# A change to a kernel

A Trainium2 kernel in raw Bass. Each change is traced through the code before it is run; then its result is given, and at the end why.

## The inputs

From the reference program:

~~~python
kernel_name = 'mk_metaformer_d1_conv_nchw128_r2_5d9802'
~~~

The reference program's inputs, by name, type and shape:

~~~text
x: float32 [4, 64, 32, 32]
L0_conv_wq: float32 [64, 64]
L0_conv_wk: float32 [64, 64]
L0_conv_wv: float32 [64, 64]
L0_conv_rel_x: float32 [4, 7]
L0_conv_rel_y: float32 [4, 7]
L0_ffn_ffn_w1: float32 [33, 19, 64, 256]
L0_ffn_ffn_b1: float32 [33, 19, 256]
L0_ffn_ffn_w2: float32 [33, 19, 256, 64]
L0_ffn_ffn_b2: float32 [33, 19, 64]
L0_ffn_wq: float32 [33, 19, 64, 64]
L0_ffn_wk: float32 [33, 19, 64, 64]
L0_ffn_wv: float32 [33, 19, 64, 64]
L0_ffn_wo: float32 [33, 19, 64, 64]
L0_ffn_attn_mask: bool [33, 19]
L0_ffn_ffn_mask: bool [33, 19]
~~~

## The kernel

This version passes the check below. Parts that the changes do not touch are left out, as marked.

~~~python
from contextlib import ExitStack
import concourse.bass as bass
from concourse import mybir
F32 = mybir.dt.float32
F32R = mybir.dt.float32r
I32 = mybir.dt.int32
U32 = mybir.dt.uint32
U8 = mybir.dt.uint8
ALU = mybir.AluOpType
ACT = mybir.ActivationFunctionType
X = mybir.AxisListType.X
P = 128
C = 64
HH, WW = 32, 32
NPOS = HH * WW
COLS = 2 * NPOS
KS, PAD = 7, 3
HP, WP = HH + 2 * PAD, WW + 2 * PAD
BR, BC = 8, 16
KR, KC = BR + KS - 1, BC + KS - 1
NKEY = KR * KC
NCH, CH = 3, 103
NPAIR = 16
XROW, YROW = 64, 96
TX, TY = 32 + KC - 1, 32 + KR - 1
NB, NOPS, HID = 33, 19, 256
NTILE = 16
NT = 2 * NTILE
NKC = NPOS // P
SCALE = float(C) ** -0.5
LN_C_EPS, LN_T_EPS = 1e-6, 1e-5
GBANK = (2, 6, 7, 6)
BBANK = (4, 5, 6, 7)
W2COLS = 2 * C + 2 + 1
def build(nc, x, w_qk, w_q, w_v, bias_tables, key_onehot, masks, ident, mean_mat, spread_mat, iotas,
          attn_mask, ffn_mask, attn_pack, ffn_w1, ffn_pack, out):
    with ExitStack() as ctx:
        def sb(name, shape, dt=F32):
            return ctx.enter_context(nc.sbuf_tensor(name, shape, dt))
        def sem(name):
            return ctx.enter_context(nc.semaphore(name))
        ps = ctx.enter_context(nc.psum_tensor("ps", [P, 8, 512], F32))
        eye = sb("eye", [P, P])
        mean_w = sb("mean_w", [P, P + 2 * 32])
        centre_w = sb("centre_w", [P, P])
        spread_w = sb("spread_w", [P, 2, P])
        idle_in = sb("idle_in", [P, 512])
        masks_xy = sb("masks_xy", [P, WW])
        wqk = sb("wqk", [P, P])
        wq_nat = sb("wq_nat", [C, C])
        wv_bd = sb("wv_bd", [P, P])
        rel_tab = sb("rel_tab", [C, TX + TY])
        tabs = sb("tabs", [P, (KC + KR) * 2 * 32])
        gx = tabs[:, 0:KC * 64].rearrange("p (s a r) -> p s a r", a=2, r=32)
        gy = tabs[:, KC * 64:(KC + KR) * 64].rearrange("p (s a r) -> p s a r", a=2, r=32)
        osum = tabs[:, 0:COLS]
        eps_c = sb("eps_c", [P, 2])
        ones_c = sb("ones_c", [P, 1])
        spare = sb("spare", [P, 1])
        x2 = sb("x2", [P, 2, HH, WW])
        xc = sb("xc", [P, COLS])
        sq = sb("sq", [P, COLS])
        h2 = sb("h2", [P, COLS])
        arena = sb("arena", [P, 2 * 2 * NKC * 512])
        n_q, n_k, n_v = 4 * NPOS, 4 * HP * WP, 2 * HP * WP
        q_aug = arena[:, 0:n_q].rearrange("p (a h w) -> p a h w", a=4, w=WW)
        k_aug = arena[:, n_q:n_q + n_k].rearrange("p (a h w) -> p a h w", a=4, w=WP)
        v_pad = arena[:, n_q + n_k:n_q + n_k + n_v].rearrange("p (a h w) -> p a h w", a=2, w=WP)
        prt = arena.rearrange("p (a b c q) -> p a b c q", a=2, b=2, c=NKC)
        q_st = sb("q_st", [P, 2, 2, BR * BC])
        v_st = sb("v_st", [P, 2, NCH * CH])
        v_key = sb("v_key", [P, 2, NCH, P])
        prob = sb("prob", [P, 2, 2, NCH * CH])
        prob_t = sb("prob_t", [P, 2, 2, NCH, P])
        negmax = sb("negmax", [P, 2, 2])
        rowsum = sb("rowsum", [P, 2, 2])
        rinv = sb("rinv", [P, 2, 2])
        masks8 = sb("masks8", [NOPS, 2, NB], U8)
        kinds = sb("kinds", [NOPS, 2, NB])
        iota = sb("iota", [NOPS, NB])
        ahead = sb("ahead", [NOPS, 2, 2 * NB])
        ahead_i = sb("ahead_i", [NOPS, NB + 1], I32)
        table = sb("table", [1, NOPS * (NB + 1)], I32)
        top8 = sb("top8", [1, 8])
        idx8 = sb("idx8", [1, 8], U32)
        wa = sb("wa", [C, 4, C])
        qk_bd = sb("qk_bd", [P, P])
        vo_bd = sb("vo_bd", [P, P])
        h_st = sb("h_st", [P, 2, 2, 2, NPOS], F32R)
        g_st = sb("g_st", [P, 2, 2, NPOS], F32R)
        h_f, g_f = h_st.bitcast(F32), g_st.bitcast(F32)
        vk = sb("vk", [P, 2, NKC, P])
        pr = sb("pr", [P, 2, NPOS])
        w1d = sb("w1d", [P, HID])
        w1_hi = sb("w1_hi", [P, HID], F32R)
        w1_st = sb("w1_st", [P, HID], F32R)
        w2p = sb("w2p", [P, W2COLS])
        hid = xc.rearrange("p (a b) -> p a b", a=4)
        hid2 = sq.rearrange("p (a b) -> p a b", a=4)
        next_steps = nc.dram_tensor("next_steps", (NOPS, NB + 1), I32, kind="Internal").ap()
        names = """x0_loaded x1_loaded eye_loaded w_loaded c_loaded m_loaded t_loaded tabs_zeroed mean_loaded s_loaded zeroed w_zeroed eps_set
            idle_set centre_ready centred centre_copied squared var_ready std_ready normed tab_ready tab_copied qk_ready q_copied
            k_copied v_ready v_copied bias_ready bias_added q_staged v_staged scores_ready
            negmax_ready exp_done rinv_ready probs_ready probs_turned pt_copied v_turned
            vk_copied pv_done mixed spread_ready row_turned dve_step op_max decided passed
            info_read section_done ffn_done table_ready table_spilled table_loaded
            inv_ready aw_loaded fw_loaded fold_ready fold_a fold_d g_ready g_high g_low
            vo_ready vo_copied s_ready s_negmax s_exp s_rinv s_prob s_turned s_pt s_pv
            a_stored w1_act w1_dve high_low_act high_low_dve hid_ready relu_act relu_dve
            hid_down z_ready summed stored""".split()
        S = {n: sem(n) for n in names}
        x_parts = [[x[2 * h + b2] for h in range(2)] for b2 in range(2)]
        o_parts = [[out[2 * h + b2].rearrange("c r w -> c (r w)") for h in range(2)] for b2 in range(2)]
        x2f = x2.rearrange("p a h w -> p (a h w)")
        block = ctx.enter_context(nc.Block())
        readers = 5
        def routing(eng):
            name = eng.engine.name
            op, entry, step, cur, last, stride, am, fm, n_att, n_ffn, event = (
                eng.alloc_register(f"{name}_{k}")
                for k in "op entry step cur last stride am fm n_att n_ffn event".split())
            for reg in (n_att, n_ffn, event, cur):
                eng.reg_mov(reg, 0)
            def sections():
                return eng.snap(n_att, min_val=0, max_val=NB) + eng.snap(n_ffn, min_val=0, max_val=NB)
            def load_next():
                eng.wait_ge(S["table_loaded"], 16)
                eng.wait_ge(S["decided"], sections() + 1)
                eng.sem_inc(S["passed"], 1)
                eng.load(op, idx8[0:1, 0:1])
                at = (eng.snap(op, min_val=0, max_val=NOPS - 1) * (NB + 1)
                      + eng.snap(cur, min_val=0, max_val=NB))
                eng.load(entry, table[0:1, bass.ds(at, 1)])
                eng.sem_inc(S["info_read"], 1)
                eng.reg_alu(step, entry, 2, op=ALU.arith_shift_right)
# ... lines 136 to 139 left out
            def run_event(attention, feed_forward):
                def section(mask, work, done):
                    with eng.If(eng.snap(mask, min_val=0, max_val=2) > 0):
                        work(eng.snap(n_att, min_val=0, max_val=NB),
                             eng.snap(n_ffn, min_val=0, max_val=NB),
                             eng.snap(event, min_val=0, max_val=NB),
                             eng.snap(eng.snap(step, min_val=0, max_val=NB - 1) * NOPS
                                      + eng.snap(op, min_val=0, max_val=NOPS - 1)))
                        eng.reg_add(done, done, 1)
                section(am, attention, n_att)
# ... lines 150 to 152 left out
            def run(attention, feed_forward):
                eng.reg_mov(last, step)
                with eng.Fori(step, NB, stride):
                    run_event(attention, feed_forward)
                    eng.reg_alu(stride, step, last, op=ALU.subtract)
                    eng.reg_mov(last, step)
            return load_next, run, sections
        @block.sync
        def _(sp):
# ... lines 162 to 174 left out
            for b in range(4):
                sp.dma_start(k_aug[C:P, b, :, :], key_onehot).then_inc(S["c_loaded"], 16)
            sp.wait_ge(S["table_ready"], 1)
            sp.dma_start(next_steps, ahead_i[:]).then_inc(S["table_spilled"], 16)
            sp.wait_ge(S["table_spilled"], 16)
            sp.dma_start(table[:], next_steps.rearrange("p n -> (p n)").unsqueeze(0)
                         ).then_inc(S["table_loaded"], 16)
            def attention(a, f, ev, row):
                sp.wait_ge(S["fold_d"], a + 1)
                sp.dma_start(wa[:], attn_pack[bass.ds(row, 1)].rearrange("o c k d -> (o c) k d")
                             ).then_inc(S["aw_loaded"], 16)
            def feed_forward(a, f, ev, row):
                sp.wait_ge(S["ffn_done"], f + 1)
                for h in range(2):
                    sp.dma_start(w1d[C * h:C * h + C, :],
                                 ffn_w1[bass.ds(row, 1)].rearrange("o c k -> (o c) k")
                                 ).then_inc(S["fw_loaded"], 16)
                sp.dma_start(w2p[:], ffn_pack[bass.ds(row, 1)].rearrange("o p k -> (o p) k")
                             ).then_inc(S["fw_loaded"], 16)
            load_next, run, sections = routing(sp)
            load_next()
            run(attention, feed_forward)
            base = sp.snap(4 * sp.snap(sections()))
            for j in range(4):
                sp.wait_ge(S["summed"], base + j + 1)
                sp.sem_inc(S["passed"], 1)
                for h in range(2):
                    sp.dma_start(o_parts[j // 2][h][:, (j % 2) * 512:(j % 2) * 512 + 512],
                                 osum[C * h:C * h + C, j * 512:j * 512 + 512]).then_inc(S["stored"], 16)
            sp.wait_ge(S["stored"], 16 * 8)
        @block.gpsimd
        def _(pool):
            nc.gpsimd.memset(ones_c[:], 1.0)
            nc.gpsimd.memset(wv_bd[:], 0.0).then_inc(S["w_zeroed"], 1)
            nc.gpsimd.memset(gx[:], 0.0)
            nc.gpsimd.memset(gy[:], 0.0).then_inc(S["tabs_zeroed"], 1)
            nc.gpsimd.memset(k_aug[0:C], 0.0)
            nc.gpsimd.memset(v_pad[:], 0.0)
            nc.gpsimd.memset(v_st[:], 0.0)
            nc.gpsimd.memset(prob[:], 0.0)
            nc.gpsimd.memset(qk_bd[:], 0.0)
            nc.gpsimd.memset(vo_bd[:], 0.0).then_inc(S["zeroed"], 1)
            def stage(b2, hb, xb, p, early=False):
                if early:
                    if xb == 0:
                        pool.wait_ge(S["q_copied"], 8)
                        pool.wait_ge(S["v_copied"], 4)
                    pool.wait_ge(S["bias_added"], 6 + 4 * xb)
                else:
                    pool.wait_ge(S["scores_ready"], p - 1)
                for h in range(2):
                    src = q_aug[:, bass.ds(2 * h + b2, 1), bass.ds(BR * hb, BR), BC * xb:BC * xb + BC]
                    ins = nc.gpsimd.tensor_tensor(
                        q_st[:, xb, h, :].rearrange("p (a r c) -> p a r c", a=1, c=BC), src,
                        ones_c[:].unsqueeze(2).unsqueeze(3).broadcast_to([P, 1, BR, BC]), ALU.mult)
                ins.then_inc(S["q_staged"], 1)
                if not early:
                    pool.wait_ge(S["v_turned"], p - 1)
                src = v_pad[:, bass.ds(b2, 1), bass.ds(BR * hb, KR), BC * xb:BC * xb + KC]
                nc.gpsimd.tensor_tensor(
                    v_st[:, xb, 0:NKEY].rearrange("p (a r c) -> p a r c", a=1, c=KC), src,
                    ones_c[:].unsqueeze(2).unsqueeze(3).broadcast_to([P, 1, KR, KC]), ALU.mult
                    ).then_inc(S["v_staged"], 1)
            for xb in range(2):
                stage(0, 0, xb, xb, early=True)
            pool.wait_ge(S["bias_added"], 12)
            for xb in range(2):
                stage(0, 1, xb, 2 + xb)
            pool.wait_ge(S["bias_added"], 16)
            with pool.Fori(2, 8) as r:
                b2 = pool.snap(r // 4)
                hb = pool.snap(r % 4)
                for xb in range(2):
                    stage(b2, hb, xb, 2 * r + xb)
            def add_up(j):
                s = slice(j * 512, j * 512 + 512)
                nc.gpsimd.tensor_tensor(osum[:, s], x2f[:, s], h2[:, s], ALU.add
                                        ).then_inc(S["summed"], 1)
            load_next, run, sections = routing(pool)
            load_next()
            for j in range(4):
                pool.wait_ge(S["normed"], 4 + j + 1)
                add_up(j)
            def attention(a, f, ev, row):
                for j in range(4):
                    pool.wait_ge(S["a_stored"], 4 * a + j + 1)
                    pool.sem_inc(S["passed"], 1)
                    add_up(j)
            def feed_forward(a, f, ev, row):
                for j in range(4):
                    pool.wait_ge(S["z_ready"], 4 * f + j + 1)
                    pool.sem_inc(S["passed"], 1)
                    add_up(j)
            run(attention, feed_forward)
        @block.tensor
        def _(pe):
            def centre(j):
                nc.tensor.matmul(ps[:, j, :], centre_w[:], x2f[:, j * 512:j * 512 + 512],
                                 start=True, stop=True).then_inc(S["centred"], 1)
            def variance(k, j):
                pe.wait_ge(S["squared"], 4 * k + j + 1)
                if j >= 2:
                    pe.wait_ge(S["normed"], 4 * k + j - 1)
                for s in range(4):
                    mm = nc.tensor.matmul(ps[32 * s:32 * s + 32, 4 + 2 * (j % 2), 0:P], mean_w[:, P:P + 32],
                                          sq[:, j * 512 + P * s:j * 512 + P * s + P], start=True, stop=True)
                mm.then_inc(S["var_ready"], 1)
            def spread(k, j):
                pe.wait_ge(S["inv_ready"], 4 * k + j + 1)
                for odd in range(2):
                    for r in range(2):
                        mm = nc.tensor.matmul(ps[:, 4 + 2 * (j % 2) + r, P * odd:P * odd + P],
                                              spread_w[C * r:C * r + C, odd, :],
                                              sq[C * r:C * r + C, j * 512:j * 512 + P], start=True, stop=True)
                mm.then_inc(S["spread_ready"], 1)
# ... lines 290 to 317 left out
            def queries_keys(j):
                pe.wait_ge(S["normed"], j + 1)
                for h in range(2):
                    if j >= 2:
                        pe.wait_ge(S["k_copied"], 2 * (j - 2) + h + 1)
                    nc.tensor.matmul(ps[:, 2 * (j % 2) + h, :], wqk[C * h:C * h + C, :],
                                     h2[C * h:C * h + C, j * 512:j * 512 + 512],
                                     start=True, stop=True).then_inc(S["qk_ready"], 1)
            def conv_values(j):
                pe.wait_ge(S["k_copied"], j + 5)
                nc.tensor.matmul(ps[:, j, :], wv_bd[:], h2[:, j * 512:j * 512 + 512],
                                 start=True, stop=True).then_inc(S["v_ready"], 1)
            h4 = h2.rearrange("p (a h w) -> p a h w", a=2, w=WW)
            def biases(k):
                for w in range(8 * k, 8 * k + 8):
                    cols = slice(w % 8 * 64, w % 8 * 64 + 64)
                    nc.tensor.matmul(ps[0:C, BBANK[k], cols],
                                     gx[:, (-w) % KC, :, :].rearrange("p a r -> p (a r)"),
                                     h4[:, :, :, w], start=True, stop=True)
                    mm = nc.tensor.matmul(ps[C:P, BBANK[k], cols],
                                          gy[:, (-w) % KR, :, :].rearrange("p a r -> p (a r)"),
                                          h4[:, :, w, :], start=True, stop=True)
                mm.then_inc(S["bias_ready"], 1)
            queries_keys(0)
            queries_keys(1)
            pe.wait_ge(S["normed"], 4)
            biases(0)
            biases(1)
            queries_keys(2)
            biases(2)
            queries_keys(3)
            biases(3)
            for j in range(4):
                conv_values(j)
            def scores(b2, hb, xb, p, early=False):
                pe.wait_ge(S["q_staged"], p + 1)
                if not early:
                    pe.wait_ge(S["exp_done"], p - 1)
                for h in range(2):
                    mm = nc.tensor.matmul(
                        ps[:, 2 * xb + h, 0:NKEY], q_st[:, xb, h, :],
                        k_aug[:, bass.ds(2 * h + b2, 1), bass.ds(BR * hb, KR), BC * xb:BC * xb + KC],
                        start=True, stop=True)
                mm.then_inc(S["scores_ready"], 1)
            def turn_values(pp, p, first=False):
                pe.wait_ge(S["v_staged"], p + 1)
                if not first:
                    pe.wait_ge(S["vk_copied"], p)
                for c in range(NCH):
                    mm = nc.tensor.transpose(ps[0:CH, 6, c * P:c * P + P],
                                             v_st[:, pp, c * CH:c * CH + CH], eye[:])
                mm.then_inc(S["v_turned"], 1)
            def turn_probs(pp, p, first=False):
                pe.wait_ge(S["probs_ready"], p + 1)
                if not first:
                    pe.wait_ge(S["pt_copied"], p)
                for h in range(2):
                    for c in range(NCH):
                        mm = nc.tensor.transpose(ps[0:CH, 4 + h, c * P:c * P + P],
                                                 prob[:, pp, h, c * CH:c * CH + CH], eye[:])
                mm.then_inc(S["probs_turned"], 1)
            def mix(pp, p, first=False):
                pe.wait_ge(S["pt_copied"], p + 1)
                pe.wait_ge(S["vk_copied"], p + 1)
                if not first:
                    pe.wait_ge(S["mixed"], p)
                for c in range(NCH):
                    for h in range(2):
                        mm = nc.tensor.matmul(ps[C * h:C * h + C, 7, 0:P],
                                              v_key[0:CH, pp, c, C * h:C * h + C],
                                              prob_t[0:CH, pp, h, c, :],
                                              start=(c == 0), stop=(c == NCH - 1))
                mm.then_inc(S["pv_done"], 1)
            pe.wait_ge(S["c_loaded"], 16 * 5)
            scores(0, 0, 0, 0, early=True)
            scores(0, 0, 1, 1, early=True)
            pe.wait_ge(S["bias_added"], 12)
            turn_probs(0, 0, first=True)
            pe.wait_ge(S["bias_added"], 16)
            turn_values(0, 0, first=True)
            def rest_of_first(b2, hb):
                scores(b2, hb, 0, 2)
                turn_values(1, 1)
                mix(0, 0, first=True)
                turn_probs(1, 1)
                scores(b2, hb, 1, 3)
                turn_values(0, 2)
                mix(1, 1)
            rest_of_first(0, 1)
            with pe.Fori(2, 8) as r:
                b2 = pe.snap(r // 4)
                hb = pe.snap(r % 4)
                for xb in range(2):
                    p = 2 * r + xb - 2
                    turn_probs(xb, p)
                    scores(b2, hb, xb, p + 2)
                    turn_values(1 - xb, p + 1)
                    mix(xb, p)
            def turn_row(bank, src=h2):
                nc.tensor.transpose(ps[0:1, bank, 0:P], src[:, 0:1], eye[:]).then_inc(S["row_turned"], 1)
            turn_probs(0, 14)
            turn_row(1, x2f)
            turn_values(1, 15)
            centre(0)
            mix(0, 14)
            turn_probs(1, 15)
            pe.wait_ge(S["decided"], 1)
            centre(1)
            centre(2)
            mix(1, 15)
            variance(1, 0)
            pe.wait_ge(S["mixed"], NPAIR)
            centre(3)
            variance(1, 1)
            spread(1, 0)
            spread(1, 1)
            variance(1, 2)
# ... lines 435 to 439 left out
            def attention(a, f, ev, row):
# ... lines 441 to 448 left out
                mm.then_inc(S["fold_ready"], 1)
                base = pe.snap(NT * a)
                parts = pe.snap(16 * pe.snap(a + f))
                def queries(b2, c):
                    if (b2, c) == (1, 1):
                        pe.wait_ge(S["g_low"], 8 * a + 4)
                    s0 = b2 * NPOS + c * 512
                    nc.tensor.matmul(ps[:, GBANK[2 * b2 + c], :], qk_bd[:], h2[:, s0:s0 + 512],
                                     start=True, stop=True).then_inc(S["g_ready"], 1)
                def values(b2, chunks, bank):
                    for i, c in enumerate(chunks):
                        s0 = b2 * NPOS + c * P
                        mm = nc.tensor.matmul(ps[:, bank + i // 4, (i % 4) * P:(i % 4) * P + P],
                                              h2[:, s0:s0 + P], vo_bd[:], start=True, stop=True)
                    mm.then_inc(S["vo_ready"], 1)
# ... lines 464 to 477 left out
                def tile_turn(n):
                    pe.wait_ge(S["s_prob"], base + n + 1)
                    if n == 0:
                        pe.wait_ge(S["vo_copied"], 3 * a + 1)
                    else:
                        pe.wait_ge(S["s_pt"], base + n)
                    for c in range(NKC):
                        mm = nc.tensor.transpose(ps[:, 4 + c // 4, (c % 4) * P:(c % 4) * P + P],
                                                 pr[:, n % 2, c * P:c * P + P], eye[:])
                    mm.then_inc(S["s_turned"], 1)
# ... lines 488 to 541 left out
            def feed_forward(a, f, ev, row):
                pe.wait_ge(S["normed"], 8)
                pe.wait_ge(S["w1_act"], f + 1)
                pe.wait_ge(S["w1_dve"], 2 * f + 2)
                parts = pe.snap(16 * pe.snap(a + f))
                def up(t):
                    b2, s0 = t // 2, t % 2 * 512
# ... lines 549 to 559 left out
                def down(t):
                    pe.wait_ge(S["relu_act"], 8 * f + 2 * t + 2)
                    pe.wait_ge(S["relu_dve"], 8 * f + 2 * t + 2)
                    src = hid if t % 2 == 0 else hid2
                    for c in range(2):
                        for h in range(2):
                            mm = nc.tensor.matmul(ps[C * h:C * h + C, 4 + t % 3, :],
                                                  w2p[:, c * C:c * C + C], src[:, 2 * h + c, :],
                                                  start=(c == 0), stop=(c == 1))
                    mm.then_inc(S["hid_down"], 1)
# ... lines 570 to 582 left out
        def _(act):
            def load_table(func):
                nc.scalar.activation(spare[:, 0:1], eps_c[:, 0:1], func)
            def square(k, j):
                act.wait_ge(S["centred"], 4 * k + j + 1)
                nc.scalar.activation(sq[:, j * 512:j * 512 + 512], ps[:, j, :],
                                     ACT.Square).then_inc(S["squared"], 1)
                nc.scalar.copy(xc[:, j * 512:j * 512 + 512], ps[:, j, :]).then_inc(S["centre_copied"], 1)
            def root(k, j):
                act.wait_ge(S["var_ready"], 4 * k + j + 1)
                nc.scalar.activation(sq[:, j * 512:j * 512 + P], ps[:, 4 + 2 * (j % 2), 0:P], ACT.Sqrt,
                                     bias=eps_c[:, k:k + 1]).then_inc(S["std_ready"], 1)
# ... lines 595 to 605 left out
            act.wait_ge(S["tab_ready"], 1)
            for h in range(2):
                for tab, at, n in ((gx, 0, KC), (gy, TX, KR)):
                    src = ps[C * h:C * h + C, 7, at:at + 1]
                    shifted = bass.AP(tensor=src.tensor, offset=src.offset,
                                      ap=[list(src.ap[0]), [1, n], [1, 32]])
                    nc.scalar.copy(tab[C * h:C * h + C, :, h, :], shifted
                                   ).then_inc(S["tab_copied"], 1)
            square(0, 0)
            square(0, 1)
            root(0, 0)
            square(0, 2)
            root(0, 1)
            square(0, 3)
            root(0, 2)
            root(0, 3)
            act.wait_ge(S["zeroed"], 1)
            for j in range(4):
                for h in range(2):
                    act.wait_ge(S["qk_ready"], 2 * j + h + 1)
                    r0 = 16 * (j % 2)
                    nc.scalar.copy(q_aug[0:C, 2 * h + j // 2, r0:r0 + 16, :],
                                   ps[0:C, 2 * (j % 2) + h, :].rearrange("p (r w) -> p r w", w=WW)
                                   ).then_inc(S["q_copied"], 1)
                    nc.scalar.copy(k_aug[0:C, 2 * h + j // 2, PAD + r0:PAD + r0 + 16, PAD:PAD + WW],
                                   ps[C:P, 2 * (j % 2) + h, :].rearrange("p (r w) -> p r w", w=WW)
                                   ).then_inc(S["k_copied"], 1)
            for j in range(4):
                act.wait_ge(S["v_ready"], j + 1)
                r0 = PAD + 16 * (j % 2)
                nc.scalar.copy(v_pad[:, j // 2, r0:r0 + 16, PAD:PAD + WW],
                               ps[:, j, :].rearrange("p (r w) -> p r w", w=WW)
                               ).then_inc(S["v_copied"], 1)
            def exps(pp, p, early=False):
                act.wait_ge(S["negmax_ready"], p + 1)
                if not early:
                    act.wait_ge(S["probs_turned"], p - 1)
                for h in range(2):
                    ins = nc.scalar.activation(prob[:, pp, h, 0:NKEY], ps[:, 2 * pp + h, 0:NKEY],
                                               ACT.Exp, bias=negmax[:, pp, h:h + 1],
                                               accum_out=rowsum[:, pp, h:h + 1])
                ins.then_inc(S["exp_done"], 1)
            def copy_turned(pp, p, early=False):
                act.wait_ge(S["probs_turned"], p + 1)
                if not early:
                    act.wait_ge(S["pv_done"], p - 1)
                for h in range(2):
                    ins = nc.scalar.copy(prob_t[0:CH, pp, h, :, :],
                                         ps[0:CH, 4 + h, 0:NCH * P].rearrange("p (c q) -> p c q", c=NCH))
                ins.then_inc(S["pt_copied"], 1)
            exps(0, 0, early=True)
            exps(1, 1, early=True)
            for pp in range(2):
                copy_turned(pp, pp, early=True)
                exps(pp, pp + 2)
            with act.Fori(1, 7) as r:
                for pp in range(2):
                    copy_turned(pp, 2 * r + pp)
# ... lines 664 to 676 left out
            def high(t, h):
                rows = slice(C * h, C * h + C)
                nc.scalar.copy(h_st[rows, t // 2, h, 0, t % 2 * 512:t % 2 * 512 + 512],
                               h2[rows, t * 512:t * 512 + 512]).then_inc(S["high_low_act"], 1)
            def low(parts, t, h):
                act.wait_ge(S["high_low_dve"], parts + 4 * t + 2 + 2 * h)
                s = slice(t % 2 * 512, t % 2 * 512 + 512)
                nc.scalar.copy(h_st[C * (1 - h):C * (1 - h) + C, t // 2, h, 1, s],
                               h_f[C * h:C * h + C, t // 2, h, 1, s]).then_inc(S["high_low_act"], 1)
            load_next, run, sections = routing(act)
# ... lines 687 to 693 left out
            def attention(a, f, ev, row):
                base = act.snap(NT * a)
                parts = act.snap(16 * act.snap(a + f))
                def query_high(b2, c, h):
                    act.wait_ge(S["g_ready"], 4 * a + 2 * b2 + c + 1)
                    nc.scalar.copy(g_st[C * h:C * h + C, b2, h, c * 512:c * 512 + 512],
                                   ps[C * h:C * h + C, GBANK[2 * b2 + c], :]
                                   ).then_inc(S["g_high"], 1)
                def copy_values(i, b2, c0, bank, banks):
                    act.wait_ge(S["vo_ready"], 3 * a + i + 1)
                    nc.scalar.copy(vk[:, b2, c0:c0 + 4 * banks, :],
                                   ps[:, bank:bank + banks, :].rearrange("p b (c d) -> p (b c) d", c=4)
                                   ).then_inc(S["vo_copied"], 1)
                def exps(n):
                    act.wait_ge(S["s_negmax"], base + n + 1)
                    if n >= 2:
                        act.wait_ge(S["s_turned"], base + n - 1)
                    nc.scalar.activation(pr[:, n % 2, :], ps[:, 2 * (n % 2):2 * (n % 2) + 2, :],
                                         ACT.Exp, bias=negmax[:, 0, n % 2:n % 2 + 1],
                                         accum_out=rowsum[:, 0, n % 2:n % 2 + 1]
                                         ).then_inc(S["s_exp"], 1)
                act.wait_ge(S["fold_ready"], a + 1)
                for h in range(2):
                    ins = nc.scalar.mul(qk_bd[C * h:C * h + C, C * h:C * h + C],
                                        ps[C * h:C * h + C, 0, 0:C], SCALE)
                ins.then_inc(S["fold_a"], 1)
                query_high(0, 0, 0)
                query_high(0, 0, 1)
                exps(0)
                copy_values(0, 0, 0, 4, 2)
                def next_high(t, h):
                    act.wait_ge(S["a_stored"], 4 * a + t + 1)
                    high(t, h)
# ... lines 727 to 739 left out
                for n in range(NT):
# ... lines 741 to 745 left out
                    q0 = (n // 2 % 4) * P
                    nc.scalar.copy(prt[:, n // 8 % 2, n % 2, :, q0:q0 + P],
                                   ps[:, 4:6, :].rearrange("p b (c q) -> p (b c) q", c=4)
                                   ).then_inc(S["s_pt"], 1)
                    if n in between:
                        between[n]()
            def feed_forward(a, f, ev, row):
                act.wait_ge(S["normed"], 8)
                act.wait_ge(S["fw_loaded"], 48 * (f + 1))
                nc.scalar.copy(w1_st[0:C, :], w1d[0:C, :]).then_inc(S["w1_act"], 1)
                parts = act.snap(16 * act.snap(a + f))
                def relu(t, h):
                    dst = hid if t % 2 == 0 else hid2
                    act.wait_ge(S["hid_ready"], 8 * f + 2 * t + h + 1)
                    if t >= 2:
                        act.wait_ge(S["hid_down"], 4 * f + t - 1)
                    nc.scalar.activation(dst[:, 2 * h, :], ps[:, 2 * h, :], ACT.Relu,
                                         bias=w2p[:, 2 * C:2 * C + 1]).then_inc(S["relu_act"], 1)
                for t in range(2):
# ... lines 765 to 782 left out
        def _(dve):
# ... lines 784 to 791 left out
            def make_table():
                steps = [0]
                def step(ins):
                    steps[0] += 1
                    ins.then_inc(S["dve_step"], 1)
                    dve.wait_ge(S["dve_step"], steps[0])
                dve.wait_ge(S["m_loaded"], 48)
                step(nc.vector.memset(ahead[:], 4.0 * NB))
                step(nc.vector.tensor_copy(kinds[:], masks8[:]))
                step(nc.vector.scalar_tensor_tensor(kinds[:, 0, :], kinds[:, 1, :], 2.0, kinds[:, 0, :],
                                                    ALU.mult, ALU.add))
                step(nc.vector.tensor_scalar(kinds[:, 1, :], kinds[:, 0, :], 0.0, 4.0 * NB,
                                             ALU.is_equal, ALU.mult))
                step(nc.vector.tensor_tensor(kinds[:, 0, :], kinds[:, 0, :], iota[:], ALU.add))
                step(nc.vector.tensor_tensor(ahead[:, 0, 0:NB], kinds[:, 0, :], kinds[:, 1, :], ALU.max))
                by, at = 1, 0
                while by < NB:
                    step(nc.vector.tensor_tensor(ahead[:, 1 - at, 0:NB], ahead[:, at, 0:NB],
                                                 ahead[:, at, by:by + NB], ALU.min))
                    by, at = 2 * by, 1 - at
                nc.vector.tensor_copy(ahead_i[:], ahead[:, at, 0:NB + 1]).then_inc(S["table_ready"], 1)
            def inverse(k, j):
                rstd = sq[:, j * 512:j * 512 + P]
                dve.wait_ge(S["std_ready"], 4 * k + j + 1)
                nc.vector.reciprocal(rstd, rstd).then_inc(S["inv_ready"], 1)
            def scale(k, j):
                at, bank = j * 512, 4 + 2 * (j % 2)
                dve.wait_ge(S["centre_copied"], 4 * k + j + 1)
                dve.wait_ge(S["spread_ready"], 4 * k + j + 1)
                nc.vector.tensor_tensor(h2[:, at:at + 512].rearrange("p (b q) -> p b q", b=2),
                                        xc[:, at:at + 512].rearrange("p (b q) -> p b q", b=2),
                                        ps[:, bank:bank + 2, 0:256], ALU.mult).then_inc(S["normed"], 1)
            inverse(0, 0)
            inverse(0, 1)
            scale(0, 0)
            scale(0, 1)
            inverse(0, 2)
            inverse(0, 3)
            scale(0, 2)
            scale(0, 3)
            make_table()
            dve.wait_ge(S["c_loaded"], 16 * 5)
            def add_bias(k, by_row):
                dve.wait_ge(S["bias_ready"], k + 1)
                for h in range(2):
                    at = C * by_row + 32 * h
                    if not by_row:
                        dst = q_aug[XROW:XROW + 32, 2 * h:2 * h + 2, :, 8 * k:8 * k + 8].rearrange(
                            "p a r w -> p w a r")
                    else:
                        dst = q_aug[YROW:YROW + 32, 2 * h:2 * h + 2, 8 * k:8 * k + 8, :].rearrange(
                            "p a r w -> p r a w")
                    nc.vector.tensor_tensor(
                        dst, ps[at:at + 32, BBANK[k], :].rearrange("p (w a r) -> p w a r", w=8, a=2),
                        masks_xy[at:at + 32, 8 * k:8 * k + 8].unsqueeze(2).unsqueeze(3)
                        .broadcast_to([32, 8, 2, HH]), ALU.add).then_inc(S["bias_added"], 1)
            for k, by_row in ((0, 0), (0, 1), (1, 0), (2, 0), (3, 0)):
                add_bias(k, by_row)
            def maxima(pp, p):
                dve.wait_ge(S["scores_ready"], p + 1)
                nc.vector.tensor_reduce(negmax[:, pp, :], ps[:, 2 * pp:2 * pp + 2, 0:NKEY], X, ALU.max,
                                        negate=True).then_inc(S["negmax_ready"], 1)
            def normalise(pp, p):
                dve.wait_ge(S["exp_done"], p + 1)
                nc.vector.reciprocal(rinv[:, pp, :], rowsum[:, pp, :]).then_inc(S["rinv_ready"], 1)
                dve.wait_ge(S["rinv_ready"], p + 1)
                for h in range(2):
                    ins = nc.vector.tensor_scalar(prob[:, pp, h, 0:NKEY], prob[:, pp, h, 0:NKEY],
                                                  rinv[:, pp, h:h + 1], None, ALU.mult)
                ins.then_inc(S["probs_ready"], 1)
            def copy_values(pp, p, early=False):
                dve.wait_ge(S["v_turned"], p + 1)
                if not early:
                    dve.wait_ge(S["pv_done"], p - 1)
                nc.vector.tensor_copy(v_key[0:CH, pp, :, :],
                                      ps[0:CH, 6, 0:NCH * P].rearrange("p (c d) -> p c d", c=NCH)
                                      ).then_inc(S["vk_copied"], 1)
            def add_mixed(b2, hb, xb, p):
                dve.wait_ge(S["pv_done"], p + 1)
                win = x2[:, bass.ds(b2, 1), bass.ds(BR * hb, BR), BC * xb:BC * xb + BC]
                nc.vector.tensor_tensor(win, win,
                                        ps[:, 7, 0:P].rearrange("p (a r c) -> p a r c", a=1, c=BC),
                                        ALU.add).then_inc(S["mixed"], 1)
            maxima(0, 0)
            add_bias(1, 1)
# ... lines 877 to 879 left out
            add_bias(3, 1)
            copy_values(0, 0, early=True)
            normalise(1, 1)
            maxima(0, 2)
            copy_values(1, 1, early=True)
            add_mixed(0, 0, 0, 0)
            normalise(0, 2)
            maxima(1, 3)
            copy_values(0, 2)
            add_mixed(0, 0, 1, 1)
            with dve.Fori(1, 7) as r:
                b2 = dve.snap(r // 4)
                hb = dve.snap(r % 4)
                for xb in range(2):
                    p = 2 * r + xb
                    normalise(1 - xb, p + 1)
                    maxima(xb, p + 2)
                    copy_values(1 - xb, p + 1)
                    add_mixed(b2, hb, xb, p)
            def decide(n, bank, ev=None):
                dve.wait_ge(S["row_turned"], n + 1)
                if ev is not None:
                    dve.wait_ge(S["info_read"], readers * ev + readers)
                dve.sem_inc(S["passed"], 1)
                nc.vector.max(top8[:], ps[0:1, bank, 0:NOPS]).then_inc(S["op_max"], 1)
                dve.wait_ge(S["op_max"], n + 1)
                dve.sem_inc(S["passed"], 1)
                nc.vector.max_index(idx8[:], top8[:], ps[0:1, bank, 0:NOPS]).then_inc(S["decided"], 1)
            def high_low(parts, t, h):
                rows = slice(C * h, C * h + C)
                s, cols = slice(t % 2 * 512, t % 2 * 512 + 512), slice(t * 512, t * 512 + 512)
                nc.vector.tensor_copy(h_st[C * (1 - h):C * (1 - h) + C, t // 2, h, 0, s],
                                      h2[rows, cols]).then_inc(S["high_low_dve"], 1)
                dve.wait_ge(S["high_low_act"], parts + 4 * t + 1 + h)
                nc.vector.tensor_tensor(h_st[rows, t // 2, h, 1, s], h2[rows, cols],
                                        h_f[rows, t // 2, h, 0, s], ALU.subtract
                                        ).then_inc(S["high_low_dve"], 1)
            def first_parts(j):
                dve.wait_ge(S["normed"], 5)
                high_low(0, 0, j)
# ... lines 920 to 940 left out
            def attention(a, f, ev, row):
                base = dve.snap(NT * a)
                parts = dve.snap(16 * dve.snap(a + f))
                def query_low(b2, c, h):
                    dve.wait_ge(S["g_high"], 8 * a + 4 * b2 + 2 * c + h + 1)
                    s = slice(c * 512, c * 512 + 512)
                    nc.vector.tensor_tensor(g_st[C * (1 - h):C * (1 - h) + C, b2, h, s],
                                            ps[C * h:C * h + C, GBANK[2 * b2 + c], :],
                                            g_f[C * h:C * h + C, b2, h, s], ALU.subtract
                                            ).then_inc(S["g_low"], 1)
                def maxima(n):
                    dve.wait_ge(S["s_ready"], base + n + 1)
                    nc.vector.tensor_reduce(negmax[:, 0, n % 2:n % 2 + 1],
                                            ps[:, 2 * (n % 2):2 * (n % 2) + 2, :],
                                            mybir.AxisListType.XY, ALU.max, negate=True
                                            ).then_inc(S["s_negmax"], 1)
                def normalise(n):
                    dve.wait_ge(S["s_exp"], base + n + 1)
                    nc.vector.reciprocal(rinv[:, 0, n % 2:n % 2 + 1], rowsum[:, 0, n % 2:n % 2 + 1]
                                         ).then_inc(S["s_rinv"], 1)
                    dve.wait_ge(S["s_rinv"], base + n + 1)
                    nc.vector.tensor_scalar(pr[:, n % 2, :], pr[:, n % 2, :],
                                            rinv[:, 0, n % 2:n % 2 + 1], None, ALU.mult
                                            ).then_inc(S["s_prob"], 1)
                def store(g):
                    dve.wait_ge(S["s_pv"], 4 * a + g + 1)
                    dve.wait_ge(S["summed"], 4 * dve.snap(a + f) + g + 1)
                    nc.vector.tensor_copy(h2[:, g * 512:g * 512 + 512], ps[:, 7 - g % 2, :]
                                          ).then_inc(S["a_stored"], 1)
                dve.wait_ge(S["fold_ready"], a + 1)
                for h in range(2):
                    ins = nc.vector.tensor_copy(vo_bd[C * h:C * h + C, C * h:C * h + C],
                                                ps[C * h:C * h + C, 1, 0:C])
                ins.then_inc(S["fold_d"], 1)
                query_low(0, 0, 0)
                query_low(0, 0, 1)
                maxima(0)
                maxima(1)
                def next_high_low(t, h):
                    dve.wait_ge(S["a_stored"], 4 * a + t + 1)
                    high_low(parts + 16, t, h)
# ... lines 982 to 1000 left out
            def feed_forward(a, f, ev, row):
# ... lines 1002 to 1007 left out
                def relu(t, h):
                    dst = hid if t % 2 == 0 else hid2
                    dve.wait_ge(S["hid_ready"], 8 * f + 2 * t + h + 1)
                    nc.vector.tensor_scalar(dst[:, 2 * h + 1, :], ps[:, 2 * h + 1, :],
                                            w2p[:, 2 * C + 1:2 * C + 2], 0.0, ALU.add, ALU.max
                                            ).then_inc(S["relu_dve"], 1)
                def store(t):
                    dve.wait_ge(S["hid_down"], 4 * f + t + 1)
                    dve.wait_ge(S["summed"], 4 * dve.snap(a + f) + t + 1)
                    nc.vector.tensor_scalar(h2[:, t * 512:t * 512 + 512], ps[:, 4 + t % 3, :],
                                            w2p[:, 2 * C + 2:2 * C + 3], None, ALU.add
                                            ).then_inc(S["z_ready"], 1)
# ... lines 1020 to 1039 left out
def constants():
# ... lines 1041 to 1065 left out
    iotas = np.tile(4.0 * np.arange(NB, dtype=np.float32), (NOPS, 1))
    return key_onehot, masks, ident, mean_mat, spread_mat, iotas
def kernel(x, L0_conv_wq, L0_conv_wk, L0_conv_wv, L0_conv_rel_x, L0_conv_rel_y,
# ... lines 1069 to 1080 left out
        table, rel, period, length, at = ((0, rel_x, KC, TX, 0) if d < half else (1, rel_y, KR, TY, TX))
# ... lines 1082 to 1091 left out
    b2 = np.concatenate([flat(L0_ffn_ffn_b2)] * 2, axis=1)[:, :, None]
# ... lines 1093 to 1109 left out
    handles = {k: nc.dram_tensor(f"in_{k}", a.shape, mybir.dt.from_np(a.dtype), kind="ExternalInput").ap()
               for k, a in arrays.items()}
    out = nc.dram_tensor("out", x.shape, F32, kind="ExternalOutput").ap()
# ... lines 1113 to 1116 left out
~~~

## The check

Each version is built for the chip and then run in the instruction-level simulator with its race detector on. The run must end, and the outputs must be finite and agree with the reference within bounds. A version can fail by a data race, a semaphore race, a deadlock, NaN or inf, wrong values, a read of memory that it has not written, or a refusal by the build. The simulator fills memory that was never written with NaN and refuses most reads of bytes that still belong to an earlier tile. The race detector takes semaphore waits and drains, with what follows from them, as order. Queue order serves between TensorE's matmuls and transposes, except in the row-tile case below; on another engine it does not order a compute instruction's write after an earlier compute instruction's read, whatever the distance. It also counts as data races, when nothing orders them, two engines on one PSUM bank and 32-partition quadrant, reads included; two matmuls from different row tiles of one tiling mode into one bank and quadrant; and two Pool instructions in which different Q7 cores both read or both write the same 16 partitions, the cores being counted from each operand's start partition. A wait on an engine's compute instruction covers its earlier compute instructions. Most reads of SBUF or PSUM bytes last written under another tensor's name are refused, padding included.

## Change 1, to the kernel above

~~~diff
--- before.py
+++ after.py
@@ -63,11 +63,11 @@
         h2 = sb("h2", [P, COLS])
         arena = sb("arena", [P, 2 * 2 * NKC * 512])
         n_q, n_k, n_v = 4 * NPOS, 4 * HP * WP, 2 * HP * WP
-        q_aug = arena[:, 0:n_q].rearrange("p (a h w) -> p a h w", a=4, w=WW)
+        q_aug = arena[:, 0:n_q].rearrange("p (a x h w) -> p a x h w", a=4, x=2, w=BC)
+        q_blk = arena[:, 0:n_q].rearrange("p (a x n q) -> p a x n q", a=4, x=2, q=BR * BC)
         k_aug = arena[:, n_q:n_q + n_k].rearrange("p (a h w) -> p a h w", a=4, w=WP)
         v_pad = arena[:, n_q + n_k:n_q + n_k + n_v].rearrange("p (a h w) -> p a h w", a=2, w=WP)
         prt = arena.rearrange("p (a b c q) -> p a b c q", a=2, b=2, c=NKC)
-        q_st = sb("q_st", [P, 2, 2, BR * BC])
         v_st = sb("v_st", [P, 2, NCH * CH])
         v_key = sb("v_key", [P, 2, NCH, P])
         prob = sb("prob", [P, 2, 2, NCH * CH])
@@ -100,7 +100,7 @@
         next_steps = nc.dram_tensor("next_steps", (NOPS, NB + 1), I32, kind="Internal").ap()
         names = """x0_loaded x1_loaded eye_loaded w_loaded c_loaded m_loaded t_loaded tabs_zeroed mean_loaded s_loaded zeroed w_zeroed eps_set
             idle_set centre_ready centred centre_copied squared var_ready std_ready normed tab_ready tab_copied qk_ready q_copied
-            k_copied v_ready v_copied bias_ready bias_added q_staged v_staged scores_ready
+            k_copied v_ready v_copied bias_ready bias_added v_staged scores_ready
             negmax_ready exp_done rinv_ready probs_ready probs_turned pt_copied v_turned
             vk_copied pv_done mixed spread_ready row_turned dve_step op_max decided passed
             info_read section_done ffn_done table_ready table_spilled table_loaded
@@ -216,19 +216,8 @@
             nc.gpsimd.memset(vo_bd[:], 0.0).then_inc(S["zeroed"], 1)
             def stage(b2, hb, xb, p, early=False):
                 if early:
-                    if xb == 0:
-                        pool.wait_ge(S["q_copied"], 8)
-                        pool.wait_ge(S["v_copied"], 4)
-                    pool.wait_ge(S["bias_added"], 6 + 4 * xb)
+                    pool.wait_ge(S["v_copied"], 4)
                 else:
-                    pool.wait_ge(S["scores_ready"], p - 1)
-                for h in range(2):
-                    src = q_aug[:, bass.ds(2 * h + b2, 1), bass.ds(BR * hb, BR), BC * xb:BC * xb + BC]
-                    ins = nc.gpsimd.tensor_tensor(
-                        q_st[:, xb, h, :].rearrange("p (a r c) -> p a r c", a=1, c=BC), src,
-                        ones_c[:].unsqueeze(2).unsqueeze(3).broadcast_to([P, 1, BR, BC]), ALU.mult)
-                ins.then_inc(S["q_staged"], 1)
-                if not early:
                     pool.wait_ge(S["v_turned"], p - 1)
                 src = v_pad[:, bass.ds(b2, 1), bass.ds(BR * hb, KR), BC * xb:BC * xb + KC]
                 nc.gpsimd.tensor_tensor(
@@ -237,10 +226,8 @@
                     ).then_inc(S["v_staged"], 1)
             for xb in range(2):
                 stage(0, 0, xb, xb, early=True)
-            pool.wait_ge(S["bias_added"], 12)
             for xb in range(2):
                 stage(0, 1, xb, 2 + xb)
-            pool.wait_ge(S["bias_added"], 16)
             with pool.Fori(2, 8) as r:
                 b2 = pool.snap(r // 4)
                 hb = pool.snap(r % 4)
@@ -350,13 +337,16 @@
             for j in range(4):
                 conv_values(j)
             def scores(b2, hb, xb, p, early=False):
-                pe.wait_ge(S["q_staged"], p + 1)
-                if not early:
+                if early:
+                    pe.wait_ge(S["q_copied"], 8)
+                    pe.wait_ge(S["bias_added"], 6 + 4 * xb)
+                else:
                     pe.wait_ge(S["exp_done"], p - 1)
                 for h in range(2):
                     mm = nc.tensor.matmul(
-                        ps[:, 2 * xb + h, 0:NKEY], q_st[:, xb, h, :],
-                        k_aug[:, bass.ds(2 * h + b2, 1), bass.ds(BR * hb, KR), BC * xb:BC * xb + KC],
+                        ps[:, 2 * xb + h, 0:NKEY],
+                        q_blk[:, 2 * h + b2, xb, hb, :],
+                        k_aug[:, 2 * h + b2, BR * hb:BR * hb + KR, BC * xb:BC * xb + KC],
                         start=True, stop=True)
                 mm.then_inc(S["scores_ready"], 1)
             def turn_values(pp, p, first=False):
@@ -404,13 +394,11 @@
                 turn_values(0, 2)
                 mix(1, 1)
             rest_of_first(0, 1)
-            with pe.Fori(2, 8) as r:
-                b2 = pe.snap(r // 4)
-                hb = pe.snap(r % 4)
+            for r in range(2, 8):
                 for xb in range(2):
                     p = 2 * r + xb - 2
                     turn_probs(xb, p)
-                    scores(b2, hb, xb, p + 2)
+                    scores(r // 4, r % 4, xb, p + 2)
                     turn_values(1 - xb, p + 1)
                     mix(xb, p)
             def turn_row(bank, src=h2):
@@ -624,8 +612,8 @@
                 for h in range(2):
                     act.wait_ge(S["qk_ready"], 2 * j + h + 1)
                     r0 = 16 * (j % 2)
-                    nc.scalar.copy(q_aug[0:C, 2 * h + j // 2, r0:r0 + 16, :],
-                                   ps[0:C, 2 * (j % 2) + h, :].rearrange("p (r w) -> p r w", w=WW)
+                    nc.scalar.copy(q_aug[0:C, 2 * h + j // 2, :, r0:r0 + 16, :].rearrange("p x r w -> p r x w"),
+                                   ps[0:C, 2 * (j % 2) + h, :].rearrange("p (r x w) -> p r x w", x=2, w=BC)
                                    ).then_inc(S["q_copied"], 1)
                     nc.scalar.copy(k_aug[0:C, 2 * h + j // 2, PAD + r0:PAD + r0 + 16, PAD:PAD + WW],
                                    ps[C:P, 2 * (j % 2) + h, :].rearrange("p (r w) -> p r w", w=WW)
@@ -836,15 +824,16 @@
                 for h in range(2):
                     at = C * by_row + 32 * h
                     if not by_row:
-                        dst = q_aug[XROW:XROW + 32, 2 * h:2 * h + 2, :, 8 * k:8 * k + 8].rearrange(
+                        dst = q_aug[XROW:XROW + 32, 2 * h:2 * h + 2, k // 2, :, 8 * (k % 2):8 * (k % 2) + 8].rearrange(
                             "p a r w -> p w a r")
                     else:
-                        dst = q_aug[YROW:YROW + 32, 2 * h:2 * h + 2, 8 * k:8 * k + 8, :].rearrange(
-                            "p a r w -> p r a w")
+                        dst = q_aug[YROW:YROW + 32, 2 * h:2 * h + 2, :, 8 * k:8 * k + 8, :].rearrange(
+                            "p a x r w -> p r (a x) w")
+                    m = dst.shape[2]
                     nc.vector.tensor_tensor(
-                        dst, ps[at:at + 32, BBANK[k], :].rearrange("p (w a r) -> p w a r", w=8, a=2),
+                        dst, ps[at:at + 32, BBANK[k], :].rearrange("p (w m r) -> p w m r", w=8, m=m),
                         masks_xy[at:at + 32, 8 * k:8 * k + 8].unsqueeze(2).unsqueeze(3)
-                        .broadcast_to([32, 8, 2, HH]), ALU.add).then_inc(S["bias_added"], 1)
+                        .broadcast_to([32, 8, m, 64 // m]), ALU.add).then_inc(S["bias_added"], 1)
             for k, by_row in ((0, 0), (0, 1), (1, 0), (2, 0), (3, 0)):
                 add_bias(k, by_row)
             def maxima(pp, p):
~~~

### Trace

1. The hunks in the diff's order:
 - Views: `q_aug` becomes [P,4,2,32,16], the new `q_blk` is [P,4,2,4,128] over the same arena elements 0..4095, and `q_st` goes.
 - Names: semaphore `q_staged` goes.
 - Pool `stage`: the q copies and the waits on `q_copied`, `bias_added` and `scores_ready` go. The early wait is `v_copied >= 4`, now for both xb. The two loose `bias_added` waits (12, 16) go.
 - PE `scores`: early waits on `q_copied` and `bias_added`, stationary `q_blk`, static indices, PSUM banks 2*xb+h.
 - PE loop: unrolled over r = 2..7.
 - ACT q copy: new destination and source views.
 - DVE `add_bias`: new destination views, a variable `m`, source and mask shapes.

2. View sizes. 4*2*32*16 = 4096 = n_q, and 4*2*4*128 = 4096. In `q_aug`, element (a,x,row,w) sits at 1024a + 512x + 16row + w. `q_blk[:, a, x, hb, q]` sits at 1024a + 512x + 128hb + q. With row = 8hb + r and q = 16r + c these are equal, which is the (r, c) order that `q_st` held and that `add_mixed` unpacks with c=BC.

3. ACT q copy. For j=3, h=1: a = 2+1 = 3, r0 = 16, destination [64,16,2,16] with steps 16, 512, 1. The source row of bank 3 splits as (16,2,16) = 512 elements, and image column 16x+w goes to (x,w). There are three free dims on each side, fp32, PSUM to SBUF on ScalarE. Shapes and placement agree.

4. DVE `add_bias`, by column. k=0 gives x=0, w 0..7; k=1 gives x=0, w 8..15; k=2 gives x=1, w 0..7; k=3 gives x=1, w 8..15. The destination is [32,8,2,32], so m=2 and 64//m = 32, the old source order (w, a, r). Correct.

5. DVE `add_bias`, by row. Destination "p r (a x) w": the step of a is 1024 and that of x is 512 with count 2, so the pair merges into one dim of count 4, step 512. The shape is [32,8,4,16], m=4, 64//4 = 16. The PSUM order is row, a, column 0..31, that is row, (a x), 16. The mask depends on partition and row only, and is broadcast to [32,8,4,16]. Each operand still has three free dims, so no shape objection arises.

6. Does every element of `q_aug` get written before `scores` reads it? Partitions 0..63 come from eight ACT copies (`q_copied` 8). Partitions 64..95 come from the column biases and 96..127 from the row biases. The DVE order is (0,0)->2, (0,1)->4, (1,0)->6, (2,0)->8, (3,0)->10, then (1,1)->12. Pair p=0 needs columns 0..15 and rows 0..7: 6 suffices. Pair p=1 needs columns 16..31: 10 = 6+4. Pairs 2 and 3 need rows 8..15: PE keeps `pe.wait_ge(S["bias_added"], 12)`. Rows 16..31 come under the kept wait for 16. Lines 877 to 879 are left out, but the count of 16 with the printed `add_bias(3, 1)` fits. The reads are covered.

7. Is `k_aug` complete? The last ACT k copy follows the last q copy, so `q_copied >= 8` alone would not cover it. However, `conv_values(3)` has `pe.wait_ge(S["k_copied"], 3 + 5)`, which is 8, earlier on PE. The one-hot half is under `c_loaded` 80. Both halves are ordered before `scores`.

8. Which waits went with the removed staging block? Formerly Pool at xb=0 waited `v_copied >= 4` before staging q, and PE waited `q_staged >= 1`. That chain also placed `scores(0,0,0,0)` after ACT's value copies. What replaces it for the PSUM banks?
 - `conv_values(j)` writes `ps[:, j, :]`, banks 0..3, and increments `v_ready`.
 - ACT then runs `act.wait_ge(S["v_ready"], j + 1)` and `nc.scalar.copy(v_pad[...], ps[:, j, :]...)`, incrementing `v_copied` to 1..4.
 - PE after `conv_values(3)` waits `c_loaded >= 80`, `q_copied >= 8` and `bias_added >= 6`, then writes `ps[:, 0, 0:308]` and `ps[:, 1, 0:308]`.

9. Does any of those three waits imply `v_copied`? `q_copied` 8 is the eighth q copy, before the v loop in ACT's stream. A wait on it covers only earlier ACT instructions. `bias_added` 6 comes from DVE, whose printed predecessors wait on `normed`'s producers, `m_loaded`, `dve_step`, `c_loaded` and `bias_ready` 1..2; `bias_ready` is incremented by PE before `conv_values`. `c_loaded` is incremented by the printed sync DMAs of `key_onehot`; sync lines 162 to 174 are left out and no printed line ties them to `v_copied`. So nothing printed orders ACT's read of bank 0 before the PE write.

10. Concrete times: PE issues conv_values(0..3) into banks 0..3. The last needs `k_copied` 8, which is also ACT's last instruction before the v loop. ACT then copies bank 0 (512 columns), bank 1, and so on. PE meanwhile finishes bank 3 and, with `q_copied` at 8 and biases perhaps already at 6, starts the scores into bank 0 while ACT is still on banks 0 and 1. The same holds for p=1: `bias_added >= 10` and banks 2, 3 against ACT's copies of banks 2 and 3. The Trainium skill's PSUM page says that TensorE writing and ScalarE reading one bank and quadrant together is a collision, and that hardware does not arbitrate. The overwrite would also damage `v_pad`.

11. Could a later wait save it? `v_staged` depends on `v_copied`, but PE waits for it first in `turn_values(0, 0)`, after both early score pairs. That is too late.

12. Remaining places. Pool `stage` p=2 waits `v_turned >= 1`, enough for slot 0 of `v_st`; p=15 waits 14. Later scores wait `exp_done >= p-1`: p=2 waits 1, p=15 waits 14, so banks 2*xb+h are free, since exp follows the max read. The unrolled loop gives r=2: p=2,3, scores 4,5 with (0,2); r=4: b2=1, hb=0; r=7: p=12,13, scores 14,15 with (1,3), the old r//4 and r%4. The moving operand [P,14,22] has 308 elements, as the output has. Names `q_st` and `q_staged` have no printed use left.

13. Weighing: layouts, counts and operand shapes hold. The dropped order between ACT's value copies (`v_copied`) and the first scores leaves PE writes to banks 0..3 unordered against ScalarE reads. That race is present on every schedule as a missing order, and precedes any wrong value seen at the end. The forecast is a data race at `scores(0, 0, 0, 0)` on PSUM bank 0.

Verdict before the run: it fails with a data race (chance of passing: 4 in 100).

### Result

The version failed with a data race.

~~~text
PsumBankConflict: PSUM bank conflict (core 0): PE WRITE(ps) and the earlier Activation READ(ps) both use PSUM bank 0, partitions 0-31, and nothing orders them: the earlier instruction is Activation instruction #42 and engine PE is only synchronized with Activation instructions through #41.
Prior Instruction I-2164 : ACT TensorCopy wait:S[v_ready]>=1 out=[dt.float32@arena_set+9989:[[16384, 128], [38, 16], [1, 32]]] in=[dt.float32@ps_set:[[4096, 128], [1, 512]]]  update:S[v_copied]++1
Current Instruction I-624 :  PE Matmult wait:S[bias_added]>=6 out=[dt.float32@ps_set:[[4096, 128], [1, 308]]] in=[dt.float32@arena_set+4096:[[16384, 128], [38, 14], [1, 22]], dt.float32@arena_set:[[16384, 128], [1, 128]]] start_tensor_calc=True stop_tensor_calc=True tile_size=(128, 128) tile_position=(0, 0) 
~~~

## Trying a fix

Steps 8 to 10 found this fault: Activation #42 is the `v_pad` copy of PSUM bank 0 (`v_ready` >= 1), the PE write is `scores(0, 0, 0, 0)`, and its waits reach Activation #41 only. Each early pair needs `v_copied` for its own two banks, 2 or 4.

~~~diff
--- before.py
+++ after.py
@@ -340,4 +340,5 @@
                 if early:
                     pe.wait_ge(S["q_copied"], 8)
+                    pe.wait_ge(S["v_copied"], 2 + 2 * xb)
                     pe.wait_ge(S["bias_added"], 6 + 4 * xb)
                 else:
~~~

`v_copied` at 2 ends the reads of banks 0 and 1 before pair 0 writes them, and at 4 those of banks 2 and 3 before pair 1. The copies wait only for `v_ready`, which `conv_values` has already raised in PE's program, so no cycle arises. Later scores follow `exp_done`. The new layout of `q_aug` has not yet been proved by a finished run; its traced indices agree, so that risk is small. Chance of passing: 92 in 100.

The patched version passed the check.

The patched version passed, so the early score pairs are now ordered behind the value copies and the new `q_aug` layout gave values within bounds; it was not run on a chip. The patch cures the fault with no more order than the bank reuse needs: pair 0 may still overlap the copies of banks 2 and 3. The direct read of `q_blk` stays. No other printed place needs mending.

## Why change 1 failed

The deciding rule is the check's, and the Trainium skill's PSUM page gives it too: a TensorE write and a ScalarE read of one bank and quadrant must be ordered. Before the change, Pool's `v_copied` wait protected these banks, passed on through `q_staged`. The page says overlapping accesses raise `PSUM_COLLISION` and corrupt reads, and an early overwrite would also spoil `v_pad`, so a chip would be harmed where the timing meets (not run).

The trace in hindsight. Steps 8 to 10 decided it and hold. Step 9 left open sync lines 162 to 174; the message settles that no order reached PE past #41. Step 10 also named p=1 and banks 2 and 3. The message does not reach that pair; the patched version orders it with `v_copied` >= 4. The patched version keeps the lines behind the view arithmetic of steps 2 to 6 and the counts of step 12, and it passed.

To carry over. When a staging step on a third engine is removed, list every wait that it passed on to the consumer, including those protecting the PSUM banks the consumer overwrites, and check that the last reader of each bank is still ordered before the consumer's write, whether by a direct wait or through other waits.
